# A change to a kernel

A Trainium2 kernel in raw Bass. Each change is traced through the code before it is run; then its result is given, and at the end why.

## The inputs

The reference program's inputs, by name, type and shape:

~~~text
x: float32 [2, 1024, 256]
ctx_1024: float32 [2, 77, 256]
L0_attn_ln_w: float32 [256]
L0_attn_ln_b: float32 [256]
L0_attn_in_proj_w: float32 [1160, 256]
L0_attn_conv_w: float32 [640, 1, 4]
L0_attn_conv_b: float32 [640]
L0_attn_dt_bias: float32 [8]
L0_attn_A_log: float32 [8]
L0_attn_D_skip: float32 [8]
L0_attn_norm_w: float32 [512]
L0_attn_out_proj_w: float32 [256, 512]
L0_ffn_gate_w: float32 [64, 256]
L0_ffn_gate_b: float32 [64]
L0_ffn_w1: float32 [64, 176, 256]
L0_ffn_w2: float32 [64, 256, 176]
L0_ffn_w3: float32 [64, 176, 256]
L0_ffn_ws1: float32 [352, 256]
L0_ffn_ws2: float32 [256, 352]
L0_ffn_ws3: float32 [352, 256]
~~~

## The kernel

This version passes the check below. Parts that the changes do not touch are left out, as marked.

~~~python
from contextlib import ExitStack
import numpy as np
import concourse.bass as bass
from concourse import mybir
F32 = mybir.dt.float32
I32 = mybir.dt.int32
U32 = mybir.dt.uint32
BF16 = mybir.dt.bfloat16
ALU = mybir.AluOpType
ACT = mybir.ActivationFunctionType
AX = mybir.AxisListType
P = 128
TOKENS, D = 2048, 256
SEQ = 1024
KD = D // P
TILES = 4
GROUP = TILES * P
GROUPS = TOKENS // GROUP
INNER, STATE, HEADS, HEAD = 512, 64, 8, 64
CONV_DIM, TAPS = INNER + 2 * STATE, 4
CB = CONV_DIM // P
PROJ = 2 * INNER + 2 * STATE + HEADS
CTX = 77
EXPERTS, TOP, CAP, FF = 64, 6, 128, 176
FH = FF // 2
SHARED = 2 * FF
SB = [(0, 128), (128, 256), (256, SHARED)]
# ... lines 28 to 32 left out
C_ID, C_LE, C_LT, C_ONE, C_IOTA, C_TOK, C_CARRY, C_PART, C_KEY = 0, 128, 256, 384, 512, 576, 592, 596, 600
# ... lines 34 to 55 left out
    def by(self, instruction):
        return instruction.then_inc(self.sem, self.unit)
class Waits:
    def __init__(self, engine):
        self.engine, self.seen = engine, {}
    def need(self, signal, g, k=None):
        count = g * signal.per + (signal.per if k is None else k)
        if g >= 0 and self.seen.get(signal, 0) < count:
            self.seen[signal] = count
            self.engine.wait_ge(signal.sem, count * signal.unit)
# ... lines 66 to 72 stand in the diff
    slots = nc.dram_tensor("slot_table", ((EXPERTS + 1) * CAP, 1), I32, kind="Internal").ap()
    x_v = x.rearrange("(g t p) d -> g p t d", p=P, t=TILES)
    xf_v = xf_dram.rearrange("(g t p) d -> g p t d", p=P, t=TILES)
    out_v = out.rearrange("(g t p) d -> g p t d", p=P, t=TILES)
    TH = TILES * HEADS
    LIST = EXPERTS + BATCH
    with ExitStack() as ctx:
        def sb(name, shape, dt=F32):
            return ctx.enter_context(nc.sbuf_tensor(name, shape, dt))
        def signal(name, per, unit=1, ahead=0):
            return Signal(nc, ctx, name, per, unit, ahead)
        bank = [ctx.enter_context(nc.psum_tensor(f"bank{i}", [P, 512], F32)) for i in range(8)]
        A, B, C, DD = bank[0:2], bank[2:4], bank[4:6], bank[6:8]
        cs = sb("cs", [P, C_ALL])
        ident, le, lt, ones = (cs[:, c:c + P] for c in (C_ID, C_LE, C_LT, C_ONE))
# ... lines 88 to 93 left out
        w_in_s = sb("w_in_s", [P, KD, PROJ])
        conv_w_s = sb("conv_w_s", [P, CB, TAPS])
# ... lines 96 to 102 stand in the diff
        gate_b_s = sb("gate_b_s", [P, EXPERTS])
        ws1_s = sb("ws1_s", [P, KD, SHARED])
# ... lines 105 to 117 left out
        zs = sb("zs", [P, TILES, INNER])
        raw = sb("raw", [P, CB, GROUP + TAPS - 1])
        conv = sb("conv", [P, CB, GROUP])
# ... lines 121 to 125 left out
        xs = sb("xs", [P, TILES, INNER])
        b_tok = sb("b_tok", [P, TILES, STATE])
        xdt = sb("xdt", [P, TILES, INNER])
# ... lines 129 to 140 left out
        y_off = sb("y_off", [P, TILES, INNER])
        yg = y_off
# ... lines 143 to 155 left out
        x2 = sb("x2", [P, TILES, D])
# ... lines 157 to 167 left out
        hs = sb("hs", [P, len(SB), GROUP])
        o_s = sb("o_s", [P, TILES, D])
# ... lines 170 to 194 left out
        s_weights = signal("s_weights", 11, 16)
# ... lines 196 to 215 left out
        s_z = signal("s_z", TILES)
# ... lines 217 to 220 left out
        s_tap = signal("s_tap", CB * TAPS)
# ... lines 222 to 230 left out
        s_xs = signal("s_xs", TILES)
        s_btok = signal("s_btok", 1)
        s_xdt = signal("s_xdt", TILES)
        m_cum = signal("m_cum", 3)
# ... lines 235 to 241 stand in the diff
        m_rows = signal("m_rows", 2 * TILES)
        s_drop = signal("s_drop", 2 * TILES)
        s_decay = signal("s_decay", 2 * TILES)
        s_m = signal("s_m", TILES)
        m_y = signal("m_y", TILES)
        m_off = signal("m_off", TILES)
        m_state = signal("m_state", TILES)
# ... lines 249 to 255 stand in the diff
        s_sumsq = signal("s_sumsq", TILES)
        t_yg = signal("t_yg", TILES)
        s_ygt = signal("s_ygt", TILES)
# ... lines 259 to 289 left out
        s_fits = signal("s_fits", 2 * TILES)
# ... lines 291 to 297 left out
        s_hm = signal("s_hm", len(SB))
        m_sh = signal("m_sh", TILES)
        s_o = signal("s_o", TILES)
        o_out = signal("o_out", 1, 16)
# ... lines 302 to 327 left out
        def half_bank(banks, t):
            return banks[t // 2][:, t % 2 * D:(t % 2 + 1) * D]
# ... lines 330 to 343 left out
        def _(sp):
            w = Waits(sp)
            def load_x(g):
                w.need(s_y1, g - 1)
                w.need(s_res, g - 1)
                x_in.by(sp.dma_start(x_s[:], x_v[g]))
            load_x(0)
            s_const.by(sp.dma_start(cs[:], cst))
# ... lines 352 to 358 stand in the diff
            s_shared.by(sp.dma_start(ws3_s[:], ws3))
            for n, (lo, hi) in enumerate(SB):
                s_shared.by(sp.dma_start(ws2_s[0:hi - lo, n, :], ws2[lo:hi, :]))
            w.need(s_blank, 0)
            s_table.by(sp.dma_start(slots.rearrange("(p n) w -> p (n w)", p=P), blank[:]))
            def move_c(g):
                w.need(s_conv, g)
# ... lines 366 to 376 stand in the diff
            def tail_and_front(g, f):
                if g + 2 < GROUPS:
                    load_x(g + 2)
                w.need(s_xf, g)
                w.need(s_scores, g)
# ... lines 382 to 389 stand in the diff
            def load_expert(q, at):
                e = number_of(sp, at, EXPERTS - 1)
                w_in_e[q].by(sp.dma_start(w13_s[:, q], w13[bass.ds(e, 1)].rearrange("o p k f -> (o p) k f")))
                w_in_e[q].by(sp.dma_start(w2_s[:, q], w2[bass.ds(e, 1)].rearrange("o (c f) d -> (o f) c d", f=FH)))
            for q in range(BATCH):
                load_expert(q, slice(q, q + 1))
            w.need(sent, GROUPS - 1)
            slots_in.by(sp.dma_start(slots_i[:], slots.rearrange("(e c) w -> e (c w)", c=CAP)))
            with sp.Fori(0, TURNS) as i:
                with sp.If(i * BATCH < n_active):
                    for q in range(BATCH):
                        w.turn(m_yo, i, q + 1)
                        sp.sem_inc(waited.sem, 1)
# ... lines 403 to 407 left out
            sp.sem_inc(waited.sem, 1)
        @block.gpsimd
        def _(pool):
# ... lines 411 to 414 left out
            def inverse_root(slot, src, scale, g, var, done, k):
                var.by(pool.tensor_scalar(var_eps[:, slot, :], src, scale, EPS, ALU.mult, ALU.add))
# ... lines 417 to 424 left out
            def residual(g):
# ... lines 426 to 442 stand in the diff
                    w.need(s_xdt, g, t + 1)
# ... lines 444 to 453 stand in the diff
                    s_sdec.by(pool.tensor_tensor(per_head(state[:, t + 1, :]), per_head(state[:, t, :]),
                                                 heads(e_tot[0:STATE, t, :]), ALU.mult))
# ... lines 456 to 463 stand in the diff
                w.need(s_slot, g, t + 1)
# ... lines 465 to 470 left out
            def tail_and_front(g, f):
                w.need(s_sumsq, g)
                inverse_root(2, sumsq[:], 1.0 / INNER, g, t_var, t_rstd, 1)
                if f is not None:
# ... lines 475 to 477 left out
                if g + 2 < GROUPS:
                    prepare(g + 2)
                scatter(g - 1, 0)
                w.need(t_mv, g, 2 * TILES)
# ... lines 482 to 489 stand in the diff
            w.need(s_elist, 0)
# ... lines 491 to 493 left out
            w.need(xf_out, GROUPS - 1)
            w.need(o_out, GROUPS - 1)
# ... lines 496 to 540 left out
        def _(act):
# ... lines 542 to 544 left out
            def channels(g):
                for t in range(TILES):
                    w.need(t_xh, g, t + 1)
                    w.need(m_x, g - 1)
                    w.need(m_dt, g - 1)
                    for k in range(KD):
                        ins = act.activation(xnt[:, k, t * P:(t + 1) * P], DD[t % 2][:, k * P:(k + 1) * P],
                                             ACT.Identity, scale=lnwb_s[:, 0, k:k + 1], bias=lnwb_s[:, 1, k:k + 1])
                    s_xnt.by(ins)
            def gate_z(g):
                for t in range(TILES):
                    w.need(m_z, g, t + 1)
                    w.need(s_yg, g - 1)
                    s_z.by(act.activation(zs[:, t, :], DD[t % 2][:], ACT.Silu))
# ... lines 559 to 565 stand in the diff
                s_conv.by(act.activation(conv[:, c, :], conv[:, c, :], ACT.Silu, bias=conv_b_s[:, c:c + 1]))
# ... lines 567 to 569 left out
            def token_major(g):
# ... lines 571 to 577 stand in the diff
                s_btok.by(act.activation(b_tok[:].rearrange("p t n -> p (t n)"), C[0][:, 0:TILES * STATE], ACT.Copy))
            def front(g):
                channels(g)
                gate_z(g)
                for c in range(CB):
                    raw_x(g, c)
                    if c:
                        conv_act(g, c - 1)
                conv_act(g, CB - 1)
                token_major(g)
                small_exp(g)
            def scan(g):
# ... lines 590 to 594 left out
                for t in range(TILES):
                    for half in range(2):
                        w.need(m_rows, g, 2 * t + half + 1)
                        w.need(m_y, g - 1)
                        for j in range(HEADS // 2):
                            h = half * (HEADS // 2) + j
                            ins = act.activation(m_s[:, t, h, :], DD[half][:, j * P:(j + 1) * P], ACT.Relu,
# ... lines 602 to 634 left out
            def route_in(g):
                for t in range(TILES):
                    w.need(t_xf, g, t + 1)
                    w.need(m_s3, g - 1)
                    s_xft.by(act.activation(xf_t[:, :, t * P:(t + 1) * P],
                                            B[t % 2][:, 0:D].rearrange("p (k c) -> p k c", k=KD), ACT.Copy))
# ... lines 641 to 645 left out
            def shared_act(g, n):
                lo, hi = SB[n]
                w.need(m_s1, g, n + 1)
# ... lines 649 to 679 stand in the diff
            w.need(s_elist, 0)
# ... lines 681 to 696 left out
        def _(dve):
# ... lines 698 to 709 left out
            def normed(dst, src, n, slot, g, rooted, k, done):
                w.need(rooted, g, k)
                for t in range(TILES):
                    done.by(dve.tensor_scalar(dst[:, t, 0:D], src[:, t, :], mv[:, n, t, 0:1],
                                              rstd[:, slot, t:t + 1], ALU.subtract, ALU.mult))
            def second_apply(g):
# ... lines 716 to 722 stand in the diff
                    s_halo.by(dve.tensor_copy(raw[:, :, 0:TAPS - 1], raw[:, :, GROUP:]))
            def first_norm(g):
                w.need(s_xh, g - 1)
                norm_stats(0, x_s, g, x_in, f_stats, f_mv, 0)
            def first_apply(g):
                w.need(f_rstd, g, 1)
                w.need(s_res, g - 1)
                for t in range(TILES):
                    s_y1.by(dve.tensor_scalar(y1[:, t, :], x_s[:, t, :], mv[:, 0, t, 0:1], rstd[:, 0, t:t + 1],
                                              ALU.subtract, ALU.mult))
                norm_stats(1, y1, g, s_y1, f_stats, f_mv, TILES)
            def conv_taps(g, c):
                w.need(s_halo, g)
# ... lines 736 to 741 stand in the diff
                for j in range(TAPS - 1):
                    w.need(s_tap, g, TAPS * c + j + 1)
                    s_tap.by(dve.scalar_tensor_tensor(out=conv[:, c, :], in0=raw[:, c, j:j + GROUP],
                                                      scalar=conv_w_s[:, c, j:j + 1], in1=conv[:, c, :],
                                                      op0=ALU.mult, op1=ALU.add))
            def dt_before(g):
                w.need(m_dt, g)
                w.need(s_dt, g - 1)
                s_dtv.by(dve.tensor_tensor(dt_v[:].rearrange("p (t h) -> p t h", h=HEADS),
                                           DD[0][:, 0:TH].rearrange("p (t h) -> p t h", h=HEADS),
                                           rows8_s[:, 0, :].unsqueeze(1).to_broadcast([P, TILES, HEADS]), ALU.add))
# ... lines 753 to 782 left out
            def inputs(g):
                for t in range(TILES):
# ... lines 785 to 787 left out
                    s_xdt.by(dve.tensor_tensor(per_head(xdt[:, t, :]), per_head(xs[:, t, :]), heads(dt[:, t, :]),
                                               ALU.mult))
            def front(g):
                halo(g)
                first_norm(g)
                first_apply(g)
                second_apply(g)
                w.need(s_const, 0)
                w.need(s_weights, 0)
                w.need(s_exp_a, 0)
                s_wout.by(dve.tensor_scalar(neg_a[:], neg_a[:], -1.0, None, ALU.mult))
# ... lines 799 to 816 stand in the diff
                rows = C[1][0:TH, 2 * TH:2 * TH + P]
# ... lines 818 to 820 left out
                s_cum.by(dve.tensor_copy(cum[:].rearrange(flat), C[1][:, 0:TH]))
# ... lines 822 to 824 left out
                s_cum.by(dve.tensor_tensor(to_end[:].rearrange(flat), C[1][:, TH:2 * TH], cum[:].rearrange(flat),
# ... lines 826 to 833 left out
            def scan(g):
# ... lines 835 to 841 left out
                w.need(m_g, g)
# ... lines 843 to 855 stand in the diff
                                             gm[:, t, :].unsqueeze(1).to_broadcast([P, HEADS, P]), ALU.mult))
# ... lines 857 to 862 stand in the diff
                    w.need(s_sumsq, g - 1)
# ... lines 864 to 871 stand in the diff
                for t in range(TILES):
                    w.need(m_out, g, t // 2 * 2 + 2)
                    w.need(s_xl, g - 1)
                    s_x1.by(dve.scalar_tensor_tensor(out=x1[:, t, :], in0=half_bank(A, t),
                                                     scalar=rstd[:, 2, t:t + 1], in1=res[:, t, :],
                                                     op0=ALU.mult, op1=ALU.add))
            def attention_max(g):
                for t in range(TILES):
                    w.need(m_sc, g, t + 1)
                    s_max.by(dve.tensor_reduce(neg_max[:, 0, t:t + 1], C[t % 2][:, 0:CTX], AX.X, ALU.max, negate=True))
            def attention_out(g):
# ... lines 883 to 885 left out
                for t in range(TILES):
# ... lines 887 to 889 left out
                    s_x2.by(dve.scalar_tensor_tensor(out=x2[:, t, :], in0=half_bank(A, t),
# ... lines 891 to 900 stand in the diff
                for t in range(TILES):
                    w.need(s_inv, g, TILES + t + 1)
                    s_scores.by(dve.tensor_scalar(xf[:, t, D:], xf[:, t, D:], inv_sum[:, 1, t:t + 1], None, ALU.mult))
                for t in range(TILES):
                    w.need(s_scores, g, t + 1)
                    s_biased.by(dve.tensor_tensor(biased[:, t, 0:EXPERTS], xf[:, t, D:], gate_b_s[:], ALU.add))
                for t in range(TILES):
                    w.need(s_biased, g, t + 1)
                    s_top.by(dve.max(top8[:, t, :], biased[:, t, 0:EXPERTS]))
                for t in range(TILES):
                    w.need(s_top, g, t + 1)
                    s_six.by(dve.memset(top8[:, t, TOP:], FAR))
                for t in range(TILES):
                    w.need(s_six, g, t + 1)
                    s_taken.by(dve.match_replace(out=taken[:, t, :], in_to_replace=top8[:, t, :],
                                                 in_values=biased[:, t, :], imm_value=-FAR))
                w.need(m_rank, g - 1)
                for t in range(TILES):
                    w.need(s_taken, g, t + 1)
                    s_chosen.by(dve.tensor_tensor(chosen[:, t, :], taken[:, t, 0:EXPERTS], biased[:, t, 0:EXPERTS],
                                                  ALU.not_equal))
                w.need(s_counts, g - 1)
                s_counts.by(dve.tensor_copy(counts[:, 0, :], counts[:, TILES, :]))
                for t in range(TILES):
                    w.need(s_chosen, g, t + 1)
                    w.need(s_counts, g, t + 1)
                    s_counts.by(dve.tensor_tensor(counts[:, t + 1, :], counts[:, t, :], chosen[:, t, :], ALU.add))
            def shared_mult(g, n):
                lo, hi = SB[n]
                w.need(m_s3, g, n + 1)
                w.need(s_hs, g, n + 1)
                s_hm.by(dve.tensor_tensor(hs[0:hi - lo, n, :], B[n % 2][0:hi - lo, :], hs[0:hi - lo, n, :],
                                          ALU.mult))
            def place(g):
                for t in range(TILES):
                    w.need(m_rank, g, t // 2 * 2 + 2)
                    s_fits.by(dve.scalar_tensor_tensor(out=fits[:, t, :], in0=rank(t), scalar=float(CAP),
                                                       in1=chosen[:, t, :], op0=ALU.is_lt, op1=ALU.mult))
                    s_fits.by(dve.scalar_tensor_tensor(out=key[:, t, :], in0=rank(t), scalar=-1.0,
                                                       in1=cs[:, C_KEY:C_KEY + EXPERTS], op0=ALU.mult, op1=ALU.add))
                for t in range(TILES):
                    w.need(s_fits, g, 2 * t + 2)
                    s_key.by(dve.tensor_tensor(key[:, t, :], key[:, t, :], fits[:, t, :], ALU.mult))
# ... lines 944 to 946 left out
                w.need(sent, g - 1)
# ... lines 948 to 958 stand in the diff
                block_out(g)
# ... lines 960 to 962 left out
                if g + 2 < GROUPS:
                    first_norm(g + 2)
                attention_max(g)
                if g + 2 < GROUPS:
                    first_apply(g + 2)
                attention_out(g)
                if f is not None:
# ... lines 970 to 972 left out
                normed(xf, x2, 3, 4, g, t_rstd, 3, s_xf)
                if g + 2 < GROUPS:
# ... lines 975 to 996 stand in the diff
            s_elist.by(dve.tensor_scalar(active, A[0][0:EXPERTS, 0:1], 1.0, None, ALU.min))
# ... lines 998 to 1000 left out
            s_elist.by(dve.tensor_scalar(e_hot[:], cs[0:EXPERTS, C_IOTA:C_IOTA + EXPERTS], e_rank, active,
                                         ALU.is_equal, ALU.mult))
            w.need(m_cnt, 0, 3)
            n_act = B[0][0:1, 128:129]
            s_elist.by(dve.memset(e_list[:, LIST:2 * LIST], float(EXPERTS)))
            s_elist.by(dve.tensor_copy(e_list[:, 0:EXPERTS], B[0][0:1, 0:EXPERTS]))
# ... lines 1007 to 1046 left out
        def _(pe):
            w = Waits(pe)
            def blocks(src, dst, n):
                for k in range(n):
                    ins = pe.transpose(dst[:, k * P:(k + 1) * P], src[:, k * P:(k + 1) * P], ident)
                return ins
            def turn_in(g):
                w.need(s_const, 0)
                for t in range(TILES):
                    w.need(s_xh, g, t + 1)
                    w.need(s_drop, g - 1)
                    if t >= 2:
                        w.need(s_xnt, g, t - 1)
                    t_xh.by(blocks(xh[:, t, :], DD[t % 2], KD))
            def project_z(g, tiles=range(TILES)):
                w.need(s_weights, 0)
                for t in tiles:
                    w.need(s_xnt, g, min(t + 3, TILES))
                    if t >= 2:
                        w.need(s_z, g, t - 1)
                    for k in range(KD):
                        ins = pe.matmul(DD[t % 2][:], xnt[:, k, t * P:(t + 1) * P], w_in_s[:, k, 0:INNER],
                                        start=(k == 0), stop=(k == KD - 1))
                    m_z.by(ins)
            def project_x(g, c):
                w.need(s_xnt, g)
                if c == 0:
                    w.need(s_z, g)
                if c == 1:
                    w.need(s_dtv, g, 1)
                if c >= 2:
                    w.need(s_raw, g, c - 1)
                for k in range(KD):
                    ins = pe.matmul(DD[(c + 1) % 2][:], w_in_s[:, k, INNER + c * P:INNER + (c + 1) * P],
                                    xnt[:, k, :], start=(k == 0), stop=(k == KD - 1))
                m_x.by(ins)
            def project_dt(g):
                w.need(s_z, g, TILES - 1)
                for t in range(TILES):
                    for k in range(KD):
                        ins = pe.matmul(DD[0][:, t * HEADS:(t + 1) * HEADS], xnt[:, k, t * P:(t + 1) * P],
                                        w_in_s[:, k, PROJ - HEADS:], start=(k == 0), stop=(k == KD - 1))
                m_dt.by(ins)
            def token_major(g):
                w.need(s_raw, g)
                for t in range(TILES):
# ... lines 1093 to 1095 left out
                    for c in range(INNER // P):
                        ins = pe.transpose(DD[t % 2][:, c * P:(c + 1) * P], conv[:, c, t * P:(t + 1) * P], ident)
# ... lines 1098 to 1101 left out
                for t in range(TILES):
                    ins = pe.transpose(C[0][:, t * STATE:(t + 1) * STATE], conv[0:STATE, CB - 1, t * P:(t + 1) * P],
                                       ident[0:STATE, 0:STATE])
                t_b.by(ins)
            def front(g):
                turn_in(g)
                project_z(g)
                project_dt(g)
                for c in range(CB):
                    project_x(g, c)
                token_major(g)
                scan_in(g)
            def scan_in(g):
                w.need(s_dt, g)
                w.need(s_fits, g - 1)
                w.need(s_elg, g - 1)
                a_all = a_s[:].rearrange(flat)
# ... lines 1119 to 1124 stand in the diff
                    ins = pe.matmul(C[0][:, t * P:(t + 1) * P], conv[0:STATE, CB - 1, t * P:(t + 1) * P],
                                    c_t[:, t * P:(t + 1) * P], start=True, stop=True)
                m_g.by(ins)
            def scan(g):
                def rows(t):
# ... lines 1130 to 1136 stand in the diff
                            h = t * HEADS + half * (HEADS // 2) + j
                            ins = pe.matmul(DD[half][:, j * P:(j + 1) * P], pick_s[:, h, :], cum_parts[:],
                                            start=True, stop=True)
                        m_rows.by(ins)
                w.need(s_parts, g)
# ... lines 1142 to 1147 stand in the diff
                        w.need(s_yoff, g, t - 1)
                    m_off.by(pe.matmul(A[t % 2][:], c_t[:, t * P:(t + 1) * P], state[:, t, :], start=True, stop=True))
                    if t + 1 < TILES:
                        rows(t + 1)
                    w.need(s_xdec, g, t + 1)
# ... lines 1153 to 1168 stand in the diff
                    w.need(s_ysum, g, min(t + 3, TILES))
                    if t >= 2:
                        w.need(s_ygt, g, t - 1)
# ... lines 1172 to 1177 stand in the diff
                    w.need(s_yoff, g)
                    for k in range(INNER // P):
                        ins = pe.matmul(half_bank(A, t), yg_t[:, t % 2, k, :], w_out_s[:, k, :],
                                        start=(k == 0), stop=(k == INNER // P - 1))
                    m_out.by(ins)
            def scores(g):
                w.need(ctx_loaded, g)
                for t in range(TILES):
                    w.need(s_xl, g, t + 1)
                    w.need(s_ygt, g)
                    if t >= 2:
                        w.need(s_xlt, g, t - 1)
                    t_xl.by(blocks(xl[:, t, :], B[t % 2], KD))
                    w.need(s_xlt, g, t + 1)
                    w.need(s_gm, g)
                    w.need(s_state, g)
                    if t >= 2:
                        w.need(s_probs, g, t - 1)
                    for k in range(KD):
                        ins = pe.matmul(C[t % 2][:, 0:CTX], xl_t[:, t % 2, k, :], ctx_t_s[:, k, :],
                                        start=(k == 0), stop=(k == KD - 1))
                    m_sc.by(ins)
            def turn_probs(g):
                for t in range(TILES):
# ... lines 1202 to 1205 left out
                    t_pr.by(pe.transpose(B[t % 2][0:CTX, 0:P], probs[:, t, :], ident))
# ... lines 1207 to 1218 left out
            def logits(g):
                for t in range(TILES):
                    w.need(s_xft, g, t + 1)
                    w.need(s_probs, g)
                    for k in range(KD):
                        ins = pe.matmul(logit(t), xf_t[:, k, t * P:(t + 1) * P], gate_s[:, k, :],
                                        start=(k == 0), stop=(k == KD - 1))
                    m_lg.by(ins)
            def shared_in(g, n):
                lo, hi = SB[n]
# ... lines 1229 to 1233 left out
                for k in range(KD):
                    ins = pe.matmul(A[n % 2][0:hi - lo, :], ws1_s[:, k, lo:hi], xf_t[:, k, :],
# ... lines 1236 to 1239 left out
                for k in range(KD):
                    ins = pe.matmul(B[n % 2][0:hi - lo, :], ws3_s[:, k, lo:hi], xf_t[:, k, :],
                                    start=(k == 0), stop=(k == KD - 1))
                m_s3.by(ins)
            def ranks(g):
                w.need(s_small, 0)
                for t in range(TILES):
                    w.need(s_chosen, g, t + 1)
                    w.need(s_counts, g, t + 1)
                    w.need(s_elg, g)
# ... lines 1250 to 1271 stand in the diff
                if f is not None:
                    project_z(f, (2, 3))
                    project_dt(f)
                    project_x(f, 0)
                    project_x(f, 1)
                turn_xf(g)
# ... lines 1278 to 1295 stand in the diff
            m_cnt.by(pe.matmul(A[0][0:EXPERTS, 0:1], counts[:, TILES, :], ones_b[:, 0:1], start=True, stop=True))
# ... lines 1297 to 1299 left out
            pe.matmul(B[0][0:1, 0:EXPERTS], cs[0:EXPERTS, C_PART:C_PART + 1], e_hot[:], start=True, stop=True)
            m_cnt.by(pe.matmul(B[0][0:1, 128:129], ones[0:EXPERTS, 0:1], e_num[:, 1:2], start=True, stop=True))
            w.need(s_slots, 0, 1)
            w.need(s_fits, GROUPS - 1)
            m_slots.by(pe.transpose(C[0][:, 0:EXPERTS + 1], slots_f[:], ident[0:EXPERTS + 1, 0:EXPERTS + 1]))
            w.need(s_elist, 0)
            n_active = number_of(pe, slice(2 * LIST, 2 * LIST + 1), EXPERTS, 1)
            pe.sem_inc(m_yo.sem, BATCH)
            with pe.Fori(0, TURNS) as i:
                with pe.If(i * BATCH < n_active):
                    def rows_in(q):
                        w.turn(xb_in[q], i)
                        w.turn(s_xbt, i, q - 1)
                        for k in range(KD):
                            ins = pe.transpose(A[q % 2][:, k * P:(k + 1) * P], xb[:, q, k * P:(k + 1) * P], ident)
                        t_xb.by(ins)
                    def down(q):
                        w.turn(s_hx, i, q + 1)
                        w.turn(s_yo, i, q - 1)
                        for c in range(2):
                            ins = pe.matmul(C[q % 2][:, 0:D], hx[:, q, c, :], w2_s[:, q, c, :],
# ... lines 1321 to 1323 left out
                    for q in range(BATCH):
# ... lines 1325 to 1329 left out
                        for m in range(2):
                            for c in range(2):
                                lo = m * FF + c * FH
                                for k in range(KD):
                                    ins = pe.matmul(B[q % 2][0:FH, (2 * m + c) * P:(2 * m + c + 1) * P],
# ... lines 1335 to 1342 left out
def kernel(x, ctx_1024, L0_attn_ln_w, L0_attn_ln_b, L0_attn_in_proj_w, L0_attn_conv_w, L0_attn_conv_b,
# ... lines 1344 to 1348 left out
    def lay(a):
        return np.ascontiguousarray(np.asarray(a))
    def on_partitions(a):
        a = np.asarray(a)
        return lay(np.swapaxes(a.reshape((a.shape[0] // P, P) + a.shape[1:]), 0, 1))
    ctx_rows = np.asarray(ctx_1024)
    of_group = np.arange(GROUPS) * GROUP // SEQ
    w13 = np.concatenate([np.asarray(L0_ffn_w1), np.asarray(L0_ffn_w3)], axis=1)
    arrays = {
        "x": lay(np.asarray(x).reshape(TOKENS, D)),
        "cst": constants(),
        "picks": row_pickers().astype(ml_dtypes.bfloat16),
        "lnwb": lay(np.stack([on_partitions(L0_attn_ln_w), on_partitions(L0_attn_ln_b)], axis=1)),
        "w_in": on_partitions(np.asarray(L0_attn_in_proj_w).T),
        "conv_w": on_partitions(np.asarray(L0_attn_conv_w)[:, 0, :]),
# ... lines 1364 to 1370 stand in the diff
        "ctx_t": lay(ctx_rows.transpose(0, 2, 1).reshape(2, KD, P, CTX).transpose(0, 2, 1, 3)[of_group]),
        "gate_t": on_partitions(np.asarray(L0_ffn_gate_w).T),
        "gate_b": lay(np.broadcast_to(np.asarray(L0_ffn_gate_b)[None], (P, EXPERTS))),
        "w13": lay(w13.transpose(0, 2, 1).reshape(EXPERTS, KD, P, 2 * FF).transpose(0, 2, 1, 3)),
        "w2": lay(np.asarray(L0_ffn_w2).transpose(0, 2, 1)),
        "ws1": on_partitions(np.asarray(L0_ffn_ws1).T),
        "ws3": on_partitions(np.asarray(L0_ffn_ws3).T),
        "ws2": lay(np.asarray(L0_ffn_ws2).T),
# ... lines 1379 to 1386 left out
~~~

## The check

Each version is built for the chip and then run in the instruction-level simulator with its race detector on. The run must end, and the outputs must be finite and agree with the reference within bounds. A version can fail by a data race, a semaphore race, a deadlock, NaN or inf, wrong values, a read of memory that it has not written, or a refusal by the build. The simulator fills memory that was never written with NaN and refuses most reads of bytes that still belong to an earlier tile.

## Change 1, to the kernel above

~~~diff
--- before.py
+++ after.py
@@ -66,7 +66,7 @@
     def turn(self, signal, i, k=None):
         k = signal.per if k is None else k
         self.engine.wait_ge(signal.sem, i * (signal.per * signal.unit) + (k + signal.ahead) * signal.unit)
-def decoder_layer(nc, x, cst, picks, lnwb, w_in, conv_w, conv_b, rows8, rows_d, norm_w, w_out, ctx_in, ctx_t,
+def decoder_layer(nc, x, cst, picks, lnwb, w_in, conv_w, conv_b, rows8, skip_w, norm_w, w_out, ctx_in, ctx_t,
                   gate_t, gate_b, w13, w2, ws1, ws3, ws2, out):
     ROW = D + EXPERTS
     xf_dram = nc.dram_tensor("xf_scratch", (TOKENS, ROW), F32, kind="Internal").ap()
@@ -96,7 +96,8 @@
         conv_b_s = sb("conv_b_s", [P, CB])
         rows8_s = sb("rows8_s", [P, 2, HEADS])
         neg_a = sb("neg_a", [P, HEADS])
-        rows_d_s = sb("rows_d_s", [P, INNER])
+        skip_w_s = sb("skip_w_s", [P, INNER // P])
+        skip_diag = sb("skip_diag", [P, INNER // P, P])
         norm_w_s = sb("norm_w_s", [P, INNER // P])
         w_out_s = sb("w_out_s", [P, INNER // P, D])
         gate_s = sb("gate_s", [P, KD, EXPERTS])
@@ -235,7 +236,7 @@
         s_cum = signal("s_cum", 2)
         s_parts = signal("s_parts", 6)
         s_ecum = signal("s_ecum", 3)
-        s_xd = signal("s_xd", TILES)
+        s_diag = signal("s_diag", INNER // P)
         s_xdec = signal("s_xdec", TILES)
         m_g = signal("m_g", 1)
         s_gm = signal("s_gm", 1)
@@ -249,7 +250,6 @@
         s_sdec = signal("s_sdec", TILES)
         s_state = signal("s_state", TILES + 1)
         s_yoff = signal("s_yoff", TILES)
-        s_skip = signal("s_skip", TILES)
         s_ysum = signal("s_ysum", TILES)
         s_yg = signal("s_yg", TILES)
         ctx_loaded = signal("ctx_loaded", 2, 16)
@@ -352,7 +352,7 @@
             s_weights.by(sp.dma_start(lnwb_s[:], lnwb))
             s_weights.by(sp.dma_start(w_in_s[:], w_in))
             for dst, src in ((pick_s, picks), (conv_w_s, conv_w), (conv_b_s, conv_b), (rows8_s, rows8),
-                             (rows_d_s, rows_d), (norm_w_s, norm_w), (w_out_s, w_out), (gate_s, gate_t),
+                             (skip_w_s, skip_w), (norm_w_s, norm_w), (w_out_s, w_out), (gate_s, gate_t),
                              (gate_b_s, gate_b)):
                 s_weights.by(sp.dma_start(dst[:], src))
             s_shared.by(sp.dma_start(ws1_s[:], ws1))
@@ -366,11 +366,16 @@
                 w.need(m_g, g - 1)
                 w.need(m_off, g - 1)
                 c_moved.by(sp.dma_start(c_t[:], conv[STATE:P, CB - 1, :]))
+            def store_out(g):
+                w.need(s_o, g)
+                o_out.by(sp.dma_start(out_v[g], o_s[:]))
             def scan(g):
                 w.need(m_sc, g - 1)
                 w.need(m_att, g - 1)
                 ctx_loaded.by(sp.dma_start(ctx_s[:], ctx_in[g]))
                 ctx_loaded.by(sp.dma_start(ctx_t_s[:], ctx_t[g]))
+                if g:
+                    store_out(g - 1)
             def front(g):
                 load_x(1)
                 move_c(g)
@@ -382,8 +387,8 @@
                 xf_out.by(sp.dma_start(xf_v[g], xf[:]))
                 if f is not None:
                     move_c(f)
-                w.need(s_o, g)
-                o_out.by(sp.dma_start(out_v[g], o_s[:]))
+                else:
+                    store_out(g)
             rounds(front, scan, tail_and_front)
             w.need(s_elist, 0)
             n_active = number_of(sp, slice(2 * LIST, 2 * LIST + 1), EXPERTS, 1)
@@ -426,17 +431,10 @@
                 w.need(s_y1, g)
                 w.need(s_x1, g - 1)
                 s_res.by(pool.tensor_tensor(res[:], x_s[:], y1[:], ALU.add))
-            def skip_input(g):
-                w.need(s_weights, 0)
-                w.need(s_tap, g)
-                for t in range(TILES):
-                    w.need(s_xs, g, t + 1)
-                    s_xd.by(pool.tensor_tensor(raw[:, t, 0:INNER], xs[:, t, :], rows_d_s[:], ALU.mult))
             def front(g):
                 prepare(g)
                 residual(g)
                 prepare(g + 1)
-                skip_input(g)
             def scan(g):
                 def decayed_input(t):
                     w.need(s_ecum, g)
@@ -444,10 +442,10 @@
                     w.need(m_state, g - 1)
                     s_xdec.by(pool.tensor_tensor(per_head(xdec[:, t, :]), per_head(xdt[:, t, :]),
                                                  heads(e_end[:, t, :]), ALU.mult))
-                def skip(t):
-                    w.need(s_xd, g, t + 1)
-                    w.need(s_yoff, g, t + 1)
-                    s_skip.by(pool.tensor_tensor(y_off[:, t, :], y_off[:, t, :], raw[:, t, 0:INNER], ALU.add))
+                def gate(t):
+                    w.need(s_ysum, g, t + 1)
+                    w.need(s_z, g, t + 1)
+                    s_yg.by(pool.tensor_tensor(yg[:, t, :], yg[:, t, :], zs[:, t, :], ALU.mult))
                 decayed_input(0)
                 for t in range(TILES):
                     w.need(s_state, g, t + 1)
@@ -456,8 +454,8 @@
                     if t + 1 < TILES:
                         decayed_input(t + 1)
                     if t:
-                        skip(t - 1)
-                skip(TILES - 1)
+                        gate(t - 1)
+                gate(TILES - 1)
             def scatter(g, t):
                 if g < 0:
                     return
@@ -482,8 +480,6 @@
                 inverse_root(4, mv[:, 3, :, 1], 1.0, g, t_var, t_rstd, 3)
                 for t in range(1, TILES):
                     scatter(g - 1, t)
-                if f is not None:
-                    skip_input(f)
             rounds(front, scan, tail_and_front)
             for t in range(TILES):
                 scatter(GROUPS - 1, t)
@@ -559,7 +555,7 @@
             def raw_x(g, c):
                 w.need(s_halo, g)
                 w.need(m_x, g, c + 1)
-                w.need(s_skip, g - 1)
+                w.need(s_tap, g - 1)
                 s_raw.by(act.activation(raw[:, c, TAPS - 1:], DD[(c + 1) % 2][:], ACT.Copy))
             def conv_act(g, c):
                 w.need(s_tap, g, TAPS * (c + 1))
@@ -571,7 +567,6 @@
                 for t in range(TILES):
                     w.need(t_x, g, t + 1)
                     w.need(s_xdt, g - 1)
-                    w.need(s_xd, g - 1)
                     s_xs.by(act.activation(xs[:, t, :], DD[t % 2][:], ACT.Copy))
                 w.need(t_b, g)
                 w.need(m_state, g - 1)
@@ -649,31 +644,31 @@
                 w.need(m_sh, g - 1)
                 s_hs.by(act.activation(hs[0:hi - lo, n, :], A[n % 2][0:hi - lo, :], ACT.Silu))
             def tail_and_front(g, f):
+                if f is not None:
+                    channels(f)
                 out_side(g)
-                if f is not None:
-                    channels(f)
                 attention(g)
                 if f is not None:
                     gate_z(f)
                     raw_x(f, 0)
                     raw_x(f, 1)
                 route_in(g)
+                if f is not None:
+                    for c in (2, 3, 4):
+                        raw_x(f, c)
                 route_exp(g)
                 if f is not None:
                     small_exp(f)
-                    raw_x(f, 2)
+                    conv_act(f, 0)
+                    conv_act(f, 1)
                 shared_act(g, 0)
                 if f is not None:
-                    conv_act(f, 0)
-                    raw_x(f, 3)
+                    conv_act(f, 2)
                 shared_act(g, 1)
                 if f is not None:
-                    conv_act(f, 1)
-                    raw_x(f, 4)
-                    conv_act(f, 2)
+                    conv_act(f, 3)
                 shared_act(g, 2)
                 if f is not None:
-                    conv_act(f, 3)
                     conv_act(f, 4)
                     token_major(f)
             rounds(front, scan, tail_and_front)
@@ -716,7 +711,7 @@
                 w.need(t_xh, g - 1)
                 normed(xh, y1, 1, 1, g, f_rstd, 2, s_xh)
             def halo(g):
-                w.need(s_skip, g - 1)
+                w.need(s_tap, g - 1)
                 if g * GROUP % SEQ == 0:
                     s_halo.by(dve.memset(raw[:, :, 0:TAPS - 1], 0.0))
                 else:
@@ -736,6 +731,7 @@
                 w.need(s_raw, g, c + 1)
                 w.need(t_b, g - 1)
                 w.need(m_g, g - 1)
+                w.need(m_y, g - 1)
                 w.need(c_moved, g - 1)
                 s_tap.by(dve.tensor_scalar(conv[:, c, :], raw[:, c, TAPS - 1:], conv_w_s[:, c, TAPS - 1:TAPS],
                                            None, ALU.mult))
@@ -799,18 +795,20 @@
                 for k in range(INNER // P):
                     s_wout.by(dve.tensor_scalar(w_out_s[:, k, :], w_out_s[:, k, :], norm_w_s[:, k:k + 1], None,
                                                 ALU.mult))
+                for c in range(INNER // P):
+                    s_diag.by(dve.tensor_scalar(skip_diag[:, c, :], ident, skip_w_s[:, c:c + 1], None, ALU.mult))
                 s_small.by(dve.tensor_copy(lt_b[:], lt))
                 s_small.by(dve.tensor_copy(ones_b[:], ones))
                 s_small.by(dve.tensor_copy(tok_i[:], cs[:, C_TOK:C_TOK + TOKENS // P]))
+                first_norm(g + 1)
+                first_apply(g + 1)
+                second_apply(g + 1)
                 dt_before(g)
                 for c in range(CB):
                     conv_taps(g, c)
                 dt_after(g)
                 inputs(g)
                 scan_in(g)
-                first_norm(g + 1)
-                first_apply(g + 1)
-                second_apply(g + 1)
             def scan_in(g):
                 w.need(m_cum, g)
                 w.need(m_rows, g - 1)
@@ -843,13 +841,9 @@
                 s_gm.by(dve.tensor_tensor(gm[:], C[0][:].rearrange("p (t l) -> p t l", t=TILES),
                                           le.unsqueeze(1).to_broadcast([P, TILES, P]), ALU.mult))
                 w.need(s_gm, g)
-                def gate(t):
+                def add_inter(t):
                     w.need(m_y, g, t + 1)
-                    w.need(s_skip, g, t + 1)
                     s_ysum.by(dve.tensor_tensor(yg[:, t, :], B[t % 2][:], y_off[:, t, :], ALU.add))
-                    w.need(s_ysum, g, t + 1)
-                    w.need(s_z, g, t + 1)
-                    s_yg.by(dve.tensor_tensor(yg[:, t, :], yg[:, t, :], zs[:, t, :], ALU.mult))
                 for t in range(TILES):
                     w.need(s_decay, g, 2 * t + 2)
                     s_m.by(dve.tensor_tensor(m_s[:, t], m_s[:, t],
@@ -857,6 +851,8 @@
                     w.need(m_state, g, t + 1)
                     w.need(s_sdec, g, t + 1)
                     s_state.by(dve.tensor_tensor(state[:, t + 1, :], C[1][0:STATE, :], state[:, t + 1, :], ALU.add))
+                    if t in (2, 3) and g:
+                        layer_out(g - 1, (2 * t - 4, 2 * t - 3))
                     w.need(m_off, g, t + 1)
                     w.need(s_ecum, g)
                     w.need(t_yg, g - 1)
@@ -864,8 +860,8 @@
                     s_yoff.by(dve.tensor_tensor(per_head(y_off[:, t, :]), per_head(A[t % 2][:]),
                                                 heads(e_cum[:, t, :]), ALU.mult))
                     if t:
-                        gate(t - 1)
-                gate(TILES - 1)
+                        add_inter(t - 1)
+                add_inter(TILES - 1)
             def block_out(g):
                 w.need(t_rstd, g, 1)
                 w.need(s_res, g)
@@ -891,10 +887,11 @@
                                                      scalar=inv_sum[:, 0, t:t + 1], in1=x1[:, t, :],
                                                      op0=ALU.mult, op1=ALU.add))
                 norm_stats(3, x2, g, s_x2, t_stats, t_mv, TILES)
-            def choose(g):
+            def choose_max(g):
                 for t in range(TILES):
                     w.need(m_lg, g, t // 2 * 2 + 2)
                     s_max.by(dve.tensor_reduce(neg_max[:, 1, t:t + 1], logit(t), AX.X, ALU.max, negate=True))
+            def choose(g):
                 for t in range(TILES):
                     w.need(s_elg, g, t + 1)
                     s_inv.by(dve.reciprocal(inv_sum[:, 1, t:t + 1], exp_sum[:, 1, t:t + 1]))
@@ -948,11 +945,11 @@
                 for t in range(TILES):
                     w.need(s_order, g, t + 1)
                     s_slot.by(dve.tensor_scalar(slot_i[:, t, :], top_key[:, t, :], -1.0, float(KEY), ALU.mult, ALU.add))
-            def layer_out(g):
-                for t in range(TILES):
+            def layer_out(g, tiles):
+                for t in tiles:
                     w.need(m_sh, g, t // 2 * 2 + 2)
                     w.need(o_out, g - 1)
-                    s_o.by(dve.tensor_tensor(o_s[:, t, :], half_bank(DD, t), x2[:, t, :], ALU.add))
+                    s_o.by(dve.tensor_tensor(o_s[:, t, :], half_bank(C, t % 2), x2[:, t, :], ALU.add))
             def tail_and_front(g, f):
                 if f is not None:
                     halo(f)
@@ -975,22 +972,25 @@
                     second_apply(g + 2)
                 if f is not None:
                     conv_taps(f, 0)
+                    conv_taps(f, 1)
+                choose_max(g)
+                if f is not None:
+                    conv_taps(f, 2)
                 choose(g)
                 shared_mult(g, 0)
                 if f is not None:
-                    conv_taps(f, 1)
+                    conv_taps(f, 3)
+                shared_mult(g, 1)
+                if f is not None:
+                    conv_taps(f, 4)
                     dt_after(f)
-                shared_mult(g, 1)
                 place(g)
-                if f is not None:
-                    conv_taps(f, 2)
-                    conv_taps(f, 3)
                 shared_mult(g, 2)
                 if f is not None:
-                    conv_taps(f, 4)
                     inputs(f)
                     scan_in(f)
-                layer_out(g)
+                else:
+                    layer_out(g, range(TILES))
             rounds(front, scan, tail_and_front)
             active, e_rank = e_num[:, 1:2], e_num[:, 2:3]
             w.need(m_cnt, 0, 1)
@@ -1119,6 +1119,7 @@
                 m_cum.by(pe.matmul(C[1][:, 0:TH], le, a_all, start=True, stop=True))
                 m_cum.by(pe.matmul(C[1][:, TH:2 * TH], ones, a_all, start=True, stop=True))
                 m_cum.by(pe.matmul(C[1][0:TH, 2 * TH:2 * TH + P], a_all, le, start=True, stop=True))
+                w.need(s_o, g - 2)
                 w.need(c_moved, g)
                 w.need(s_btok, g)
                 for t in range(TILES):
@@ -1130,7 +1131,6 @@
                     for half in range(2):
                         if t == 0:
                             w.need(s_xs, g)
-                            w.need(s_o, g - 1)
                         else:
                             w.need(s_drop, g, 2 * t - 1 + half)
                         for j in range(HEADS // 2):
@@ -1142,6 +1142,8 @@
                 rows(0)
                 for t in range(TILES):
                     w.need(s_state, g, t + 1)
+                    if t in (1, 2) and g:
+                        shared_out(g - 1, (2 * t - 2, 2 * t - 1))
                     w.need(s_hs, g - 1)
                     w.need(s_x2, g - 1)
                     if t >= 2:
@@ -1153,16 +1155,23 @@
                     w.need(s_ecum, g)
                     w.need(s_cum, g)
                     m_state.by(pe.matmul(C[1][0:STATE, :], b_tok[:, t, :], xdec[:, t, :], start=True, stop=True))
+                    w.need(s_hm, g - 1)
+                    w.need(s_diag, 0)
+                    if t >= 2:
+                        w.need(s_ysum, g, t - 1)
+                    for c in range(INNER // P):
+                        pe.matmul(B[t % 2][:, c * P:(c + 1) * P], conv[:, c, t * P:(t + 1) * P],
+                                  skip_diag[:, c, :], start=(c == 0), stop=False)
                     w.need(s_m, g, t + 1)
                     w.need(s_xdt, g, t + 1)
-                    w.need(s_hm, g - 1)
-                    if t >= 2:
-                        w.need(s_ysum, g, t - 1)
                     for h in range(HEADS):
                         ins = pe.matmul(B[t % 2][:, h * HEAD:(h + 1) * HEAD], m_s[:, t, h, :],
-                                        xdt[:, t, h * HEAD:(h + 1) * HEAD], start=True, stop=True)
+                                        xdt[:, t, h * HEAD:(h + 1) * HEAD], start=False, stop=(h == HEADS - 1))
                     m_y.by(ins)
-            def block_out(g):
+                    if t == TILES - 2:
+                        if g + 1 < GROUPS:
+                            turn_in(g + 1)
+            def block_out(g, f):
                 w.need(s_wout, 0)
                 def turn_yg(t):
                     w.need(s_yg, g, t + 1)
@@ -1172,6 +1181,8 @@
                     t_yg.by(blocks(yg[:, t, :], B[t % 2], INNER // P))
                 turn_yg(0)
                 for t in range(TILES):
+                    if f is not None and t < 2:
+                        project_z(f, (t,))
                     if t + 1 < TILES:
                         turn_yg(t + 1)
                     w.need(s_ygt, g, t + 1)
@@ -1250,22 +1261,18 @@
                     pe.matmul(rank(t), lt_b[:], chosen[:, t, :], start=True, stop=False)
                     m_rank.by(pe.matmul(rank(t), ones_b[:], counts[:, t, :],
                                         start=False, stop=True))
-            def shared_out(g):
-                for t in range(TILES):
-                    w.need(s_hm, g)
-                    w.need(s_ygt, g)
-                    w.need(s_drop, g)
-                    if g + 1 < GROUPS:
-                        w.need(s_xs, g + 1)
+            def shared_out(g, tiles):
+                w.need(s_hm, g)
+                w.need(s_fits, g)
+                w.need(s_gm, min(g + 1, GROUPS - 1))
+                w.need(s_o, g, tiles[0])
+                for t in tiles:
                     for n, (lo, hi) in enumerate(SB):
-                        ins = pe.matmul(half_bank(DD, t), hs[0:hi - lo, n, t * P:(t + 1) * P],
+                        ins = pe.matmul(half_bank(C, t % 2), hs[0:hi - lo, n, t * P:(t + 1) * P],
                                         ws2_s[0:hi - lo, n, :], start=(n == 0), stop=(n == len(SB) - 1))
                     m_sh.by(ins)
             def tail_and_front(g, f):
-                block_out(g)
-                if f is not None:
-                    turn_in(f)
-                    project_z(f, (0, 1))
+                block_out(g, f)
                 scores(g)
                 turn_probs(g)
                 attend(g)
@@ -1278,18 +1285,18 @@
                 logits(g)
                 if f is not None:
                     project_x(f, 2)
+                    project_x(f, 3)
+                    project_x(f, 4)
                 shared_in(g, 0)
-                if f is not None:
-                    project_x(f, 3)
                 shared_in(g, 1)
                 ranks(g)
-                if f is not None:
-                    project_x(f, 4)
                 shared_in(g, 2)
                 if f is not None:
                     token_major(f)
                     scan_in(f)
-                shared_out(g)
+                else:
+                    shared_out(g, (0, 1))
+                    shared_out(g, (2, 3))
             rounds(front, scan, tail_and_front)
             w.need(s_hs, GROUPS - 1)
             w.need(s_hm, GROUPS - 1)
@@ -1364,7 +1371,7 @@
         "conv_b": on_partitions(L0_attn_conv_b),
         "rows8": lay(np.broadcast_to(np.stack([np.asarray(L0_attn_dt_bias), np.asarray(L0_attn_A_log)])[None],
                                      (P, 2, HEADS))),
-        "rows_d": lay(np.broadcast_to(np.repeat(np.asarray(L0_attn_D_skip), HEAD)[None], (P, INNER))),
+        "skip_w": on_partitions(np.repeat(np.asarray(L0_attn_D_skip), HEAD)),
         "norm_w": on_partitions(L0_attn_norm_w),
         "w_out": on_partitions(np.asarray(L0_attn_out_proj_w).T),
         "ctx_in": lay(ctx_rows[of_group]),
~~~

### Trace

1. Hunks in order.
- `rows_d` becomes `skip_w`; `rows_d_s` [P,512] goes, `skip_w_s` [P,4] and `skip_diag` [P,4,128] arrive.
- Signals: `s_xd` and `s_skip` go, `s_diag` (per 4) arrives.
- SP: the load list changes; `store_out(g - 1)` runs in `scan(g)`, and `store_out(g)` in the tail only when `f` is None.
- Pool: `skip_input` and `skip` go; the `zs` product becomes Pool `gate`.
- ACT: `raw_x` waits on `s_tap`; `channels(f)` precedes `out_side`; the `raw_x` and `conv_act` calls are reordered.
- DVE: `halo` waits `s_tap`; `conv_taps` waits `m_y`; `skip_diag` is built; group 1's norms move earlier; `gate` becomes `add_inter`; `layer_out(g - 1, ...)` enters `scan(g)` and reads C[0]; `choose_max` splits off.
- PE: `scan_in` waits `s_o`; `shared_out(g - 1, ...)` enters `scan(g)` and writes C[0]; skip matmuls enter the B banks; `turn_in(g + 1)` enters at t=2; `project_z(f, (t,))` enters `block_out`; the tail is reordered.
- Host: `skip_w` replaces `rows_d`.

2. Skip weights. The host array is `on_partitions` of 512 values, shape [128,4], with element [p,c] = w[c*128+p]. `conv[:, c, ...]` holds channel c*128+p on partition p. `skip_diag[:, c, :]` is `ident` scaled per partition, so conv.T @ diag gives tokens by channels c*128..c*128+127, each scaled by its own D. The values are right. The DMA list still has nine pairs plus `lnwb_s` and `w_in_s`, which makes 11 and matches `signal("s_weights", 11, 16)`. DVE waits `s_const` and `s_weights` before building the diagonal, and PE waits `s_diag` before reading it.

3. Accumulation in B. For c=0 the matmul has `start=True` over 128 partitions. The Trainium skill's PSUM page says that clears the bits of the whole bank in every quadrant written. Matmuls c=1..3 then overwrite their clear columns and set the bits. The eight head matmuls with `start=False` add to their 64-column ranges. No second start intervenes in that bank. For t=2 the first skip matmul follows `w.need(s_ysum, g, 1)`, so the read of B[0] is finished. The sum is right.

4. Does `conv` survive until the new reads? `conv_taps` now has `w.need(m_y, g - 1)`. `m_y` is incremented by the last head matmul, after the skip matmuls in PE order, and matmuls complete in program order. That closes the overwrite. In the group rounds `raw` is read only by the taps and the halo copy; `raw_x` waits for all of `s_tap`, and also for `s_halo`, so reuse is ordered.

5. Pool gate. `add_inter` writes `yg` and increments `s_ysum`; Pool waits `s_ysum, g, t + 1` and `s_z, g, t + 1`, then increments `s_yg`. `gate_z` waits `s_yg, g - 1`. These waits cover both the read and the reuse of `zs`.

6. Early norms in front(0). `first_norm(1)` needs `x_in` of group 1. SP's `load_x(1)` needs `s_y1` and `s_res` of group 0; Pool's `residual(0)` needs `s_y1` of group 0, which DVE issued earlier in `first_apply(0)`. `second_apply(1)` needs `t_xh` of group 0, and PE's `turn_in(0)` depends only on `s_xh` and ACT's `channels(0)`. No printed wait there depends on `dt_before(0)`.

7. `turn_in(g + 1)` at PE t=2. It needs all eight `s_drop` of g. The last `m_rows` they depend on come from `rows(3)`, issued earlier in the same trip. For t=2 inside it, `s_xnt` tile 1 of g+1 comes from ACT `channels(f)`, now first in the tail after ACT's scan. The ACT scan's printed waits are on `m_rows` and `m_y, g - 1`. The rest of that scan is left out, so only the printed part closes.

8. Reordered tail, g=0, f=1. PE `project_x(1,3)` needs `s_raw` 2 and `project_x(1,4)` needs `s_raw` 3; ACT issues `raw_x` 2, 3, 4 directly after `route_in`. ACT `conv_act(1,0)` and `(1,1)` need taps that DVE issues before `choose_max`. `conv_act(2)` needs `conv_taps(2)`, which precedes `choose`. `shared_mult(0)` needs `shared_act(0)`, whose preceding activations need only taps 0 and 1. The printed waits show no cycle.

9. `shared_out` in PE's scan. `half_bank(C, t % 2)` always has index 0 or 1, hence `banks[0]`: tiles 0 and 2 share C[0][:, 0:256], tiles 1 and 3 share C[0][:, 256:512]. The reuse is guarded by `w.need(s_o, g, tiles[0])`. In `scan(1)`:
- t=1: `shared_out(0, (0, 1))`, count 0*4+0 = 0, so no wait.
- t=2: `shared_out(0, (2, 3))`, count 0*4+2 = 2, so PE waits `s_o >= 2`. An earlier `need(s_o, g - 2)` in `scan_in(1)` has g = -1 and records nothing, so this wait is emitted.

10. Who brings `s_o` to 2? Only `layer_out` has `s_o.by`. With f=1 the tail of group 0 skips it. In DVE `scan(1)`, `if t in (2, 3) and g: layer_out(g - 1, (2 * t - 4, 2 * t - 3))` calls it for tiles (0, 1) at t=2. Before that call, the same trip has `w.need(m_state, g, t + 1)`, which is count 1*4+3 = 7.

11. Can `m_state` be 7 by then? PE increments it once per trip: 4 in scan(0), then trips t=0 and t=1 of scan(1) make 6. The seventh, `m_state.by(pe.matmul(C[1][0:STATE, :], ...))`, sits in trip t=2 after the `shared_out(0, (2, 3))` call. PE is stopped inside that call on `s_o >= 2`, so the count stays at 6.

12. Is there a way round? At PE t=2, `w.need(s_state, 1, 3)` asks for 5+3 = 8: the initial increment plus trips 0 and 1, which DVE can supply, so PE does reach `shared_out`. DVE's last earlier request on `m_state` is 6, so the wait for 7 is not suppressed by `seen`. DVE cannot pass it to reach `layer_out`, since its program is in order; PE cannot pass `s_o`, since a matmul behind a waiting sequencer is not issued. PE's pull-ahead of weight loads, which the Trainium skill's TensorE page describes, moves no matmul. The cycle is PE on `s_o` 2, DVE on `m_state` 7, on every schedule.

13. Other new places. `shared_out` waits `s_gm` of the next group, which DVE produces before its tile loop and which frees C[0] of the G product; no cycle. SP's `store_out(0)` in scan(1) waits for `s_o` 4 and only joins the stall. In the last tail, `shared_out(g, (0, 1))` then `(2, 3)` against `layer_out(g, range(TILES))` asks for `m_sh` 2, then 4, and would run. Only the interleaving in the scan is cyclic.

14. Weighing. The arithmetic, the PSUM accumulation and the buffer guards examined for the new skip path hold, and group 0 shows no earlier fault in printed lines. The first fault is the certain circular wait in trip t=2 of scan(1). The forecast is a deadlock.

Verdict before the run: it deadlocks (chance of passing: 3 in 100).

### Result

The version failed with a data race.

~~~text
RaceCondition: Single-core race (core 0)
READ(y_off) without proper synchronization with prior op WRITE(y_off) which is DVE instruction #119, but this READ is only synchronized with DVE instructions through #118.
Prior Instruction I-2252 : DVE TensorTensor wait:S[s_ecum]>=3 out=[dt.float32@y_off_set:[[2048, 128], [1, 512]]] in=[dt.float32@bank0_set:[[512, 128], [1, 512]], dt.float32@e_cum_set:[[32, 128], [1, 8], [0, 64]]] op=AluOpType.mult  update:S[s_yoff]++1
Current Instruction I-2261 : DVE TensorTensor wait:S[m_y]>=1 out=[dt.float32@y_off_set:[[2048, 128], [1, 512]]] in=[dt.float32@bank2_set:[[512, 128], [1, 512]], dt.float32@y_off_set:[[2048, 128], [1, 512]]] op=AluOpType.add  update:S[s_ysum]++1
~~~

## Trying a fix

The prior write #119 (I-2252, raising `s_yoff`) fills tile 0 of `y_off`; the current I-2261, `add_inter(0)` in group 0, reads it after only `m_y` >= 1. DVE is synchronized through #118, one short: program order does not make the read safe. The old `gate` waited for `s_skip`, which Pool raised after `s_yoff`; deleting that wait set the race off. Every `add_inter` call needs `s_yoff` to tile `t + 1`; the wait belongs beside the read. The cycle of steps 10 to 12 is still ahead in scan(1): PE trip 2 wants `s_o` 2 while DVE's `layer_out` stands behind `m_state` 7. Moving `layer_out` to trips 1 and 2, matching `shared_out`, supplies it and keeps both C[0] reads ahead of the last `s_state`, which `scores` awaits.

~~~diff
--- before.py
+++ after.py
@@ -843,4 +843,5 @@
                 w.need(s_gm, g)
                 def add_inter(t):
+                    w.need(s_yoff, g, t + 1)
                     w.need(m_y, g, t + 1)
                     s_ysum.by(dve.tensor_tensor(yg[:, t, :], B[t % 2][:], y_off[:, t, :], ALU.add))
@@ -852,6 +853,6 @@
                     w.need(s_sdec, g, t + 1)
                     s_state.by(dve.tensor_tensor(state[:, t + 1, :], C[1][0:STATE, :], state[:, t + 1, :], ALU.add))
-                    if t in (2, 3) and g:
-                        layer_out(g - 1, (2 * t - 4, 2 * t - 3))
+                    if t in (1, 2) and g:
+                        layer_out(g - 1, (2 * t - 2, 2 * t - 1))
                     w.need(m_off, g, t + 1)
                     w.need(s_ecum, g)
~~~

Each `s_yoff` increment precedes its `add_inter` on DVE, so the new wait can end. In scan(1), PE trip 1 gives `m_sh` 2 before `m_state` 6; DVE trip 1 then raises `s_o` to 2, freeing PE trip 2, whose `m_sh` 4 precedes `m_state` 7. Both cycles of waits are open. The remaining risk is `turn_in(g + 1)` inside PE's scan, which relies on left-out ACT lines, and any later race the first stop hid. A pass is likely. Chance of passing: 82 in 100.

The patched version passed the check.

The run shows no race report and an end without deadlock; it tested the two hunks together, so neither is proven alone, and the patched version was not run on a chip. The `s_yoff` wait cures the race. Moving `layer_out` keeps its place in the scan and gives up no part of the change. "Both cycles of waits" in the forecast is wrong: steps 10 to 12 recount one cycle.

## Why change 1 failed

The rule that decides the case is in the message: queue order on VectorE does not count as synchronization between a write and a later read. A wait must cover the write's own increment or one ordered after it, or an explicit drain must stand between. Before the change, `skip(t)` on Pool waited `s_yoff`, and the DVE add waited `s_skip`, so the order came round through Pool.

The Trainium skill's VectorE page agrees that a same-engine read after write is unsafe, but measured that one intervening DVE op removes staleness. Here three ops lie between for tile 0, and `add_inter(2)` lies between for tile 3. By that measurement a chip would likely not be harmed by this race (not run).

The trace in hindsight. What step 5 states is true, but it is incomplete. It followed the write of `yg` and the use of `zs`, but not the read of `y_off` in `add_inter`, which is the same buffer (`yg = y_off`). Step 1 lists `s_skip` as gone, and no step asks what the removed `w.need(s_skip, g, t + 1)` had ordered. Step 14's statement that group 0 shows no earlier fault is therefore false. So is its statement that the circular wait in `scan(1)` is the first fault, and the forecast of a deadlock rested on it. Step 6 says that `turn_in(0)` depends only on `s_xh` and `channels(0)`; it also waits for `s_const`, a load that SP issues without a wait, so the step's conclusion stands.

The deadlock of steps 9 to 12 recounts correctly, but the race in group 0 stopped the run first, so the cycle itself was never run. The patched version lacks it, because `layer_out` now runs in DVE trips 1 and 2.

No step asked whether `scores` or the final transpose into `C[0]` waits for the last `layer_out` reads. In the patched version the second `layer_out` precedes the last `s_state` of its scan, which `scores` awaits. For the transpose, the line that increments `s_slots` is left out, so the printed code does not settle it.

To carry over. When a detour through another engine is deleted, list what its semaphore ordered transitively, including a write and a read on the same VectorE queue. A deadlock found in a later group does not excuse skipping the removed waits of the first group.
